# A change to a kernel

A Trainium2 kernel in raw Bass. Each change is traced through the code before it is run; then its result is given, and at the end why.

## The inputs

The reference program's inputs, by name, type and shape:

~~~text
x: float32 [32, 128, 128]
ctx_1024: float32 [32, 128, 128]
L0_attn_W_in: float32 [128, 642]
L0_attn_conv_w: float32 [4, 1, 384]
L0_attn_conv_b: float32 [384]
L0_attn_dt_bias: float32 [2]
L0_attn_A_log: float32 [2]
L0_attn_D: float32 [2]
L0_attn_norm_scale: float32 [256]
L0_attn_W_out: float32 [256, 128]
L0_xattn_wq: float32 [128, 128]
L0_xattn_wk: float32 [128, 128]
L0_xattn_wv: float32 [128, 128]
L0_xattn_wo: float32 [128, 128]
L0_ffn_router_w: float32 [8, 128]
L0_ffn_gate_w: float32 [8, 512, 128]
L0_ffn_up_w: float32 [8, 512, 128]
L0_ffn_down_w: float32 [8, 128, 512]
~~~

## The kernel

This version passes the check below. Parts that the changes do not touch are left out, as marked.

~~~python
from contextlib import ExitStack
import concourse.bass as bass
from concourse import mybir
F32 = mybir.dt.float32
F32R = mybir.dt.float32r
BF16 = mybir.dt.bfloat16
I32 = mybir.dt.int32
ALU = mybir.AluOpType
ACT = mybir.ActivationFunctionType
AX_X = mybir.AxisListType.X
P = 128
EPS = 1e-5
NEG = -30000.0
# ... lines 14 to 23 stand in the diff
    NH = t["L0_attn_D"].shape[0]
    TAPS, _, CC = t["L0_attn_conv_w"].shape
    NS = (CC - DI) // 2
    NPAIR = NB // 2
    assert (S, D, DI, NH, TAPS, NS) == (P, P, 2 * P, 2, 4, 64)
    ZX = DI
    DTC = DI + CC
    x_rows = t["x"].rearrange("b s d -> s b d")
    ctx_rows = t["ctx_1024"].rearrange("b s d -> s b d")
    out_rows = out.rearrange("b s d -> s b d")
    with ExitStack() as ctx:
        own = [ctx]
        def sb(name, shape, dt=F32):
            return own[-1].enter_context(nc.sbuf_tensor(name, shape, dt))
        def sem(name):
            return ctx.enter_context(nc.semaphore(name))
        def sem2(name):
            return [sem(name + "0"), sem(name + "1")]
        bank = [ctx.enter_context(nc.psum_tensor(f"bank{i}", [P, 512], F32)) for i in range(8)]
        ident = sb("ident", [P, P])
        x_nat = sb("x_nat", [P, NB, D])
        minus_half = sb("minus_half", [P, 2])
        eps_pool = sb("eps_pool", [P, 2])
        spare_pool = sb("spare_pool", [1, 1])
        spare_dve = sb("spare_dve", [1, 1])
        xr = [[sb(f"xr{p}{j}", [P, D]) for j in range(2)] for p in range(2)]
# ... lines 50 to 53 left out
        NE = t["L0_ffn_gate_w"].shape[0]
        F = t["L0_ffn_gate_w"].shape[1]
        TOPK = 2
        TOKENS = NB * S
        CAP = TOKENS + P
        WIDE = D + 2
        rw_nat = sb("rw_nat", [NE, D])
        rw_T = sb("rw_T", [P, NE])
        before = sb("before", [P, P], BF16)
        ones_b = sb("ones_b", [P, P], BF16)
        iota_e = sb("iota_e", [P, NE])
        e_base = sb("e_base", [P, NE])
        base = sb("base", [P, NE])
        place = sb("place", [P, NB, TOPK])
        row = [[sb(f"row{p}{k}", [P, 2, WIDE]) for k in range(TOPK)] for p in range(2)]
        x2T = [sb(f"x2T{p}", [P, 2 * S]) for p in range(2)]
        lg = [sb(f"lg{p}", [P, 2, NE]) for p in range(2)]
        top = [sb(f"top{p}", [P, 2, 8]) for p in range(2)]
        top_i = [sb(f"top_i{p}", [P, 2, 8], mybir.dt.uint32) for p in range(2)]
        ex = [sb(f"ex{p}", [P, 2, NE + 1]) for p in range(2)]
        esum = [sb(f"esum{p}", [P, 2]) for p in range(2)]
        top_f = [sb(f"top_f{p}", [P, 2, TOPK]) for p in range(2)]
        hot = [sb(f"hot{p}", [P, 2, TOPK, NE]) for p in range(2)]
        both = [sb(f"both{p}", [P, 2, NE], BF16) for p in range(2)]
        pos = [sb(f"pos{p}", [P, 2, NE]) for p in range(2)]
        picked = [sb(f"picked{p}", [P, 2, TOPK, NE]) for p in range(2)]
        slot_f = [sb(f"slot_f{p}", [P, 2 * TOPK]) for p in range(2)]
# ... lines 81 to 86 stand in the diff
        ones_f = sb("ones_f", [P, 1])
        ones_rows = sb("ones_bf", [3, 2 * P], BF16)
        after = sb("after", [P, P])
        upto = sb("upto", [P, NH, P])
        future = sb("future", [P, NH, P], BF16)
        w_in = sb("w_in", [P, 2 * DI + 2 * NS + NH])
        wz_h = sb("wz_h", [P, DI], F32R)
        wz_l = sb("wz_l", [P, DI], F32R)
        cb = sb("cb", [3, CC])
        cb_part = [sb(f"cb_part{i}", [3, CC], BF16) for i in range(3)]
        cb_rest = sb("cb_rest", [3, CC])
        cb_rows = sb("cb_rows", [3, CC], BF16)
        w_out = sb("w_out", [P, NH, D])
        nscale = sb("nscale", [P, NH])
        a_log = sb("a_log", [P, NH])
        a_neg = sb("a_neg", [P, NH])
        dt_bias = sb("dt_bias", [P, NH])
        d_skip = sb("d_skip", [P, NH])
        d_diag = sb("d_diag", [P, NH, P])
        dt_v = sb("dt_v", [P, NB, NH])
        dt_e = sb("dt_e", [P, NB, NH])
        dt_half = sb("dt_half", [P, NB, NH])
        dt_a = sb("dt_a", [P, NB, NH])
# ... lines 110 to 123 left out
        pr = [[sb(f"pr{p}{j}", [P, D]) for j in range(2)] for p in range(2)]
# ... lines 125 to 129 left out
        wx_nat = {k: sb(f"{k}_nat", [P, D]) for k in ("wq", "wk", "wv", "wo")}
        wx_T = {k: sb(f"{k}_T", [P, D]) for k in ("wq", "wk", "wv", "wo")}
        wo_pad = sb("wo_pad", [P, HG, D])
# ... lines 133 to 136 left out
        a_in = [sb(f"a_in{p}", [P, 2, 2, D]) for p in range(2)]
        a_T = [sb(f"a_T{p}", [P, 2, 2 * S]) for p in range(2)]
        qk_part = [sb(f"qk_part{p}", [P, NPART, 2, 2 * S], BF16) for p in range(2)]
        qk_rest = sb("qk_rest", [P, 2, 2 * S])
        v_pad = [[sb(f"v_pad{p}{j}", [P, HEADS, 32]) for j in range(2)] for p in range(2)]
        mx = [sb(f"mx{j}", [P, HEADS]) for j in range(2)]
        nm_part = [sb(f"nm_part{j}", [P, P // HEADS, HEADS], BF16) for j in range(2)]
        nm_rest = [sb(f"nm_rest{j}", [P, HEADS]) for j in range(2)]
        nm_T = [sb(f"nm_T{j}", [NPART * HEADS, P], BF16) for j in range(2)]
        pT = [sb(f"pT{j}", [P, HG, HG * P]) for j in range(2)]
        att = [sb(f"att{j}", [P, HG * P]) for j in range(2)]
        inv = [sb(f"inv{j}", [P, HG * P]) for j in range(2)]
        scr = [nc.dram_tensor(f"scr{p}", (HEADS, 5, HD, 2, 2 * S), BF16, kind="Internal").ap() for p in range(2)]
        first = ExitStack()
        own.append(first)
        cw = sb("cw", [P, TAPS, CC])
        wconv = sb("wconv", [P, TAPS, CC])
        wconv_h = sb("wconv_h", [P, TAPS, CC], F32R)
        wconv_l = sb("wconv_l", [P, TAPS, CC], F32R)
        xT = sb("xT", [P, NB, S])
        first.close()
        own.pop()
        stack = [[sb(f"stack{p}{s_}", [KROWS, HEADS, 2 * S], BF16) for s_ in range(2)] for p in range(2)]
        early.close()
        own.pop()
        NTILE = TOKENS * TOPK // P + NE
# ... lines 163 to 169 stand in the diff
        start = sb("start", [1, NE + 1])
        coef = sb("coef", [1, NE])
        passed = sb("passed", [1, NTILE, NE])
        passed_c = sb("passed_c", [1, NTILE, NE])
        tile_e = sb("tile_e", [1, NTILE])
# ... lines 175 to 181 stand in the diff
        xs_in = [sb(f"xs_in{q}", [P, WIDE]) for q in range(DEPTH)]
        w_place = [sb(f"w_place{q}", [P, 2]) for q in range(DEPTH)]
        half_x = [sb(f"half_x{q}", [P, D]) for q in range(DEPTH)]
        xeh = [sb(f"xeh{q}", [P, P], F32R) for q in range(DEPTH)]
        xel = [sb(f"xel{q}", [P, P], F32R) for q in range(DEPTH)]
        sg = [sb(f"sg{q}", [P, F]) for q in range(2)]
        hid = [sb(f"hid{q}", [P, F]) for q in range(2)]
        hT = [sb(f"hT{q}", [P, F]) for q in range(2)]
        y_out = [sb(f"y_out{q}", [P, D]) for q in range(DEPTH)]
        part_i = [sb(f"part_i{q}", [P, 1], I32) for q in range(DEPTH)]
        NG = NB // 4
        NQ = 4
        y_in = [sb(f"y_in{q}", [P, TOPK, 4, D]) for q in range(NQ)]
        fin = [sb(f"fin{q}", [P, 4, D]) for q in range(NQ)]
        f_st = [sb(f"f_st{q}", [P, 4, 6]) for q in range(NQ)]
        f_mv = [sb(f"f_mv{q}", [P, 4, 2]) for q in range(NQ)]
        f_ve = [sb(f"f_ve{q}", [P, 4]) for q in range(NQ)]
        f_r = [sb(f"f_r{q}", [P, 4]) for q in range(NQ)]
        f_b = [sb(f"f_b{q}", [P, 4]) for q in range(NQ)]
        f_o = [sb(f"f_o{q}", [P, 4, D]) for q in range(NQ)]
        minus_half4 = sb("minus_half4", [P, 4])
        s_w = sem("weights_loaded")
        s_win = sem("w_in_loaded")
# ... lines 205 to 238 left out
        c3, rw_ld, rw_t, rw_r = sem("consts3"), sem("rw_loaded"), sem("rw_turned"), sem("rw_ready")
        pad_w = sem("pad_rows_written")
        row_c, r_tr, r_T, r_lg = sem("row_copied"), sem("r_tr"), sem("r_T"), sem("r_logits")
        rt, r_ex, r_cnt, r_slot, sc_d = sem("rt_chain"), sem("r_ex"), sem("r_cnt"), sem("r_slot"), sem2("scattered")
        tab = sem("table_chain")
        wn_ld = [sem2(f"wn_ld{k}") for k in range(3)]
        wn_tr, wn_hi, wn_taken = sem("wn_tr"), sem("wn_hi"), [sem(f"wn_taken{k}") for k in range(3)]
        xs_ld = [sem(f"xs_loaded{q}") for q in range(DEPTH)]
        m_tr, m_hi, m_lo, m_g, m_u = (sem(n) for n in ("m_tr", "m_hi", "m_lo", "m_g", "m_u"))
        m_sg, m_hid, m_ht, m_hT, m_o, m_y, m_half = (sem(n) for n in ("m_sg", "m_hid", "m_ht", "m_hT", "m_o", "m_y", "m_half"))
        p_sc = [sem(f"parts_scattered{q}") for q in range(DEPTH)]
        f_ld = [sem(f"f_loaded{q}") for q in range(NQ)]
        f_mom = sem("f_moments")
        f_c, f_v, f_rr, f_bb, f_n, f_w = sem("f_summed"), sem("f_v"), sem("f_rr"), sem("f_bb"), sem("f_n"), [sem(f"f_written{q}") for q in range(NQ)]
        block = ctx.enter_context(nc.Block())
        def hand_over(eng):
            eng.drain().then_inc(early_done, 1)
            eng.wait_ge(early_done, 5)
        turned = ((bank[2], bank[3], bank[4]), (bank[5], bank[6], bank[1]))
        C0 = D
        def wait(eng, s, v):
            if not isinstance(v, int) or v > 0:
                eng.wait_ge(s, v)
        def wait_apart(eng, s, v, written=0):
            eng.wait_ge(s, v)
            if eng is nc.gpsimd:
                wait(eng, spare_w, written)
# ... lines 266 to 278 stand in the diff
                    for step, ahead in steps:
                        i = turn * DEPTH + u + ahead
                        if not isinstance(turn, int) or 0 <= i < NTILE:
                            step(i, (u + ahead) % DEPTH, turn + (u + ahead) // DEPTH)
            rounds(-1)
            rounds(0)
            with eng.Fori(1, NTILE // DEPTH - 1) as turn:
                rounds(turn)
            rounds(NTILE // DEPTH - 1)
            rounds(NTILE // DEPTH)
        def rounds_of_pairs(eng, half):
            def a_round(n, p, turn):
                for j in range(2):
                    half(n, p, turn, j, lambda k: not isinstance(n, int) or 0 <= n + k < NPAIR)
            for n in range(-1, 4):
                a_round(n, n % 2, n // 2)
            with eng.Fori(2, NPAIR // 2 - 1) as i:
                a_round(i * 2, 0, i)
                a_round(i * 2 + 1, 1, i)
            for n in range(NPAIR - 2, NPAIR):
                a_round(n, n % 2, n // 2)
            last_half(half, 0)
        def last_half(half, i):
            n = NPAIR + i // 2
            half(n, n % 2, n // 2, i % 2, lambda k: 0 <= n + k < NPAIR)
# ... lines 304 to 309 left out
        def pairs(eng, body):
            body(0, 0, True, True, 0)
            body(1, 1, True, True, 0)
            with eng.Fori(1, NPAIR // 2 - 1) as i:
                body(i * 2, 0, True, True, i)
                body(i * 2 + 1, 1, True, True, i)
            body(NPAIR - 2, 0, True, False, NPAIR // 2 - 1)
            body(NPAIR - 1, 1, False, False, NPAIR // 2 - 1)
        @block.sync
        def _(sp):
            for g in range(2):
                sp.dma_start(x_nat[:, 4 * g:4 * g + 4, :], x_rows[:, 4 * g:4 * g + 4, :]).then_inc(s_xl[g], 16)
            sp.dma_start(w_in[:, :], t["L0_attn_W_in"]).then_inc(s_win, 16)
            sp.dma_start(cw[:, :, :].rearrange("p k c -> p (k c)"),
                         t["L0_attn_conv_w"].rearrange("k a c -> a (k c)").to_broadcast([P, TAPS * CC])).then_inc(s_w, 16)
            sp.dma_start(cb[:, :], t["L0_attn_conv_b"][None, :].to_broadcast([3, CC])).then_inc(s_w, 16)
            sp.dma_start(w_out[:, :, :], t["L0_attn_W_out"].rearrange("(h p) e -> p h e", p=P)).then_inc(s_w, 16)
            with nc.allow_non_contiguous_dma(reason="256 scales, once"):
                sp.dma_start(nscale[:, :], t["L0_attn_norm_scale"].rearrange("(h p) -> p h", p=P)).then_inc(s_w, 16)
            for dst, name in ((a_log, "A_log"), (dt_bias, "dt_bias"), (d_skip, "D")):
                sp.dma_start(dst[:, :], t["L0_attn_" + name][None, :].to_broadcast([P, NH])).then_inc(s_w, 16)
            for g in range(2, NB // 4):
                sp.dma_start(x_nat[:, 4 * g:4 * g + 4, :], x_rows[:, 4 * g:4 * g + 4, :]).then_inc(s_xl[g], 16)
# ... lines 333 to 338 stand in the diff
                g, q = divmod(h, HG)
                sp.dma_start(wo_pad[32 * q:32 * q + HD, g, :], wx_T["wo"][HD * h:HD * h + HD, :]).then_inc(s_wop, 16)
            def load_a(n, p):
                if isinstance(n, int) and n < 2:
                    sp.wait_ge(ln_d, n + 1)
                else:
                    sp.wait_ge(ln_d, NPAIR)
                    sp.wait_ge(tr_ps, n - 1)
                sp.dma_start(a_in[p][:, 0, :, :], x_nat[:, bass.ds(n * 2, 2), :]).then_inc(a_ld[p], 16)
                sp.dma_start(a_in[p][:, 1, :, :], ctx_rows[:, bass.ds(n * 2, 2), :]).then_inc(a_ld[p], 16)
            def restack(n, p, k):
                sp.wait_ge(q_st, 3 * n + 3)
                w = scr[p]
                for i in range(NPART):
                    sp.dma_start(w[:, i, :, :, :].rearrange("h d a s -> h d (a s)"),
                                 qk_part[p][:, i, :, :].rearrange("q a s -> q (a s)")).then_inc(scr_w[p], 16)
                for i in range(2):
                    sp.dma_start(w[:, NPART + i, :, 1, :], qk_part[p][:, i, 1, :]).then_inc(scr_w[p], 16)
                sp.wait_ge(scr_w[p], k * 80 + 80)
                if not isinstance(n, int) or n >= 2:
                    sp.wait_ge(t_ps, 8 * n - 8)
                for s_ in range(NPART):
                    for a, first in ((0, 0), (1, s_)):
                        sp.dma_start(stack[p][a][24 * s_:24 * s_ + 24, :, :],
                                     w[:, first:first + NPART, :, a, :].rearrange("h i d s -> (i d) h s")).then_inc(st_ld[p], 16)
            load_a(0, 0)
            load_a(1, 1)
            restack(0, 0, 0)
            def half(n, p, turn, j, has):
                if j == 0 and has(0) and has(2):
                    load_a(n + 2, p)
                if j == 1 and has(2):
                    restack(*pair_at(n, p, turn, 2))
            srcs = [t["L0_ffn_gate_w"], t["L0_ffn_up_w"], t["L0_ffn_down_w"]]
            def load_w(k, e):
                wait(sp, wn_tr, (e - 2) * 3 + k + 1)
                if k < 2:
                    src = srcs[k][e:e + 1, :, :].rearrange("e (c f) d -> f (e c) d", c=FC)
                else:
                    src = srcs[k][e:e + 1, :, :].rearrange("e h (c f) -> h (e c) f", c=FC)
                sp.dma_start(w_nat[k][e % 2][:, :, :], src).then_inc(wn_ld[k][e % 2], 16)
            for e in range(2):
                for k in range(3):
                    load_w(k, e)
            rounds_of_pairs(sp, half)
            for i in range(1, 4):
                last_half(half, i)
            hand_over(sp)
# ... lines 387 to 396 stand in the diff
                wait(sp, m_half, i - DEPTH + 1)
                at = sp.value_load(tile_row[0:1, bass.ds(i, 1)], min_val=0, max_val=PAD_ROW + (NE - 1) * P)
                sp.dma_start(xs_in[q][:, :], slots[bass.ds(at, P), :]).then_inc(xs_ld[q], 16)
            tiles(sp, (load_tile, 0))
            for q in range(DEPTH):
                sp.wait_ge(p_sc[q], 16 * NTILE // DEPTH)
            by_token = parts[0:TOKENS * TOPK, :].rearrange("(k m s) d -> s k m d", k=TOPK, s=S)
            def load_y(g):
                wait(sp, f_c, g - NQ + 1)
                for k in range(TOPK):
                    sp.dma_start(y_in[g % NQ][:, k, :, :], by_token[:, k, g * 4:g * 4 + 4, :]).then_inc(f_ld[g % NQ], 16)
            for g in range(NG):
                load_y(g)
            for g in range(NG):
                sp.wait_ge(f_n, g + 1)
                sp.dma_start(out_rows[:, g * 4:g * 4 + 4, :], f_o[g % NQ][:, :, :]).then_inc(f_w[g % NQ], 16)
            for q in range(NQ):
                sp.wait_ge(f_w[q], 16 * NG // NQ)
        @block.gpsimd
        def _(pool):
            written = [0]
            def const(tile, fills, value):
                if written[0]:
                    pool.wait_ge(s_pool, written[0])
                nc.gpsimd.memset(tile, value).then_inc(s_pool, 1)
                for op, base, pattern, cm, fill in fills:
                    written[0] += 1
                    pool.wait_ge(s_pool, written[0])
                    nc.gpsimd.affine_select(out=tile, in_=tile, compare_op=op, fill=fill, base=base,
                                            pattern=pattern, channel_multiplier=cm).then_inc(s_pool, 1)
# ... lines 427 to 439 left out
            assert written[0] == POOL1, written[0]
# ... lines 441 to 443 left out
                const(sel_sum[:, 32 * q:32 * q + 32], [(ALU.not_equal, -(32 * q + HD), [[0, 32]], 1, 1.0)], 0.0)
            const(sel_max[:, :, :], [(ALU.not_equal, -HEADS * i, [[-1, HEADS], [0, P]], 1, 1.0) for i in range(NPART)], 0.0)
            const(mask_q[:, :, :], [(ALU.is_gt, 0, [[0, HG], [1, P]], -1, 0.0)], NEG)
            const(mask_k[:, :, :], [(ALU.is_gt, 0, [[0, HG], [-1, P]], 1, 0.0)], NEG)
            const(wo_pad[:, :, :], [], 0.0)
            for p in range(2):
                for j in range(2):
                    const(v_pad[p][j][:, :, :], [], 0.0)
                    const(v_pad[p][j][:, :, HD:HD + 1], [], 1.0)
            assert written[0] == POOLN, written[0]
            made = [0]
            def const3(ins):
                made[0] += 1
                ins.then_inc(c3, 1)
            def sel3(tile, op, base_, pattern, fill):
                pool.wait_ge(c3, made[0])
                const3(nc.gpsimd.affine_select(out=tile, in_=tile, compare_op=op, fill=fill, base=base_, pattern=pattern,
                                               channel_multiplier=-1))
            const3(nc.gpsimd.memset(before[:, :], 1.0))
            sel3(before[:, :], ALU.is_gt, 0, [[1, P]], 0.0)
            const3(nc.gpsimd.memset(ones_b[:, :], 1.0))
            const3(nc.gpsimd.iota(iota_e[:, :], pattern=[[1, NE]], base=0, channel_multiplier=0, allow_small_or_imprecise_dtypes=True))
# ... lines 466 to 471 stand in the diff
                nc.gpsimd.tensor_tensor(ua[j][:, :, :], upto[:, :, :],
                                        dt_a[:, bass.ds(n * 2 + j, 1), :].rearrange("p b h -> p (b h)")[:, :, None].to_broadcast([P, NH, S]),
                                        ALU.mult).then_inc(ua_r[j], 1)
            def skip_step(n, j):
                pool.wait_ge(w_raw[j], n + 1)
                nc.gpsimd.tensor_tensor(w_sb[j][:, :, :], w_sb[j][:, :, :], d_diag[:, :, :],
                                        ALU.add).then_inc(w_r[j], 1)
            pool.wait_ge(s_dt, 4)
            pool.wait_ge(s_prep, PREP)
            for j in range(2):
                ua_step(0, j)
            def rms_step(n, p):
                pool.wait_ge(o_ev[1], n + 1)
                nc.gpsimd.tensor_tensor(r_gate[p][:, :], ss_eps[p][:, :], minus_half[:, :], ALU.pow).then_inc(rg_r, 1)
            def ln_rstd(n, p, base):
                pool.wait_ge(ln_v, (n + base) * 2 + 2)
                nc.gpsimd.tensor_tensor(v_eps[p][:, :], mv[p][:, :, 1], eps_pool[:, :], ALU.add).then_inc(ln_e, 1)
                pool.wait_ge(ln_e, n + base + 1)
                nc.gpsimd.tensor_tensor(r_ln[p][:, :], v_eps[p][:, :], minus_half[:, :], ALU.pow).then_inc(ln_r, 1)
            def body(n, p, nxt, nxt2, turn):
                for j in range(2):
                    if nxt:
                        ua_step(n + 1, j)
                    skip_step(n, j)
                if not isinstance(n, int) or n:
                    ln_rstd(n - 1, 1 - p, 0)
                rms_step(n, p)
            pairs(pool, body)
            ln_rstd(NPAIR - 1, 1, 0)
# ... lines 501 to 506 stand in the diff
                                             in_=row[p][k][:, j, :], in_offset=None).then_inc(sc_d[p], 16)
            def half(n, p, turn, j, has):
                if j == 0 and has(-1):
                    ln_rstd(n - 1, 1 - p, NPAIR)
                if j == 1 and has(-2):
                    for b in range(2):
                        for k in range(TOPK):
# ... lines 514 to 521 stand in the diff
            for i in range(1, 4):
                last_half(half, i)
            def scatter_parts(i, q, turn):
                wait_apart(pool, m_y, i + 1, i + NPAIR)
                nc.gpsimd.indirect_dma_start(out=parts, out_offset=bass.IndirectOffsetOnAxis(ap=part_i[q][:, 0:1], axis=0),
                                             in_=y_out[q][:, :], in_offset=None).then_inc(p_sc[q], 16)
            tiles(pool, (scatter_parts, 0))
            for g in range(NG):
                pool.wait_ge(f_v, g + 1)
                nc.gpsimd.tensor_tensor(f_r[g % NQ][:, :], f_ve[g % NQ][:, :], minus_half4[:, :], ALU.pow).then_inc(f_rr, 1)
        def dt_products(pe, g):
            pe.wait_ge(s_xT, g + 1)
            for k in range(4):
                m = 4 * g + k
                last = pe.matmul(bank[6][:, NH * m:NH * m + NH], xT[:, m, :], w_in[:, DTC:DTC + NH], start=True, stop=True)
            last.then_inc(s_dtps, 1)
        @block.tensor
        def _(pe):
            pe.wait_ge(s_pool, 10)
            for g in range(NB // 4):
                pe.wait_ge(s_xl[g], 16)
                if g >= 2:
                    pe.wait_ge(s_xT, g - 1)
# ... lines 545 to 561 left out
            def front_tr(n, p, k):
                pe.wait_ge(a_ld[p], k * 32 + 32)
                wait(pe, v_r, n)
                wait(pe, rt, (n - 4) * RT + 1 if not isinstance(n, int) or n >= 4 else 0)
# ... lines 566 to 606 left out
            def seg(n, p, j):
# ... lines 608 to 610 left out
                if isinstance(n, int) and n == 0:
# ... lines 612 to 628 left out
            def oo(n, p, j):
# ... lines 630 to 634 left out
                for h in range(NH):
                    pe.matmul(bank[7][:, 0:D], y_sb[j][:, h, :], w_out[:, h, :], start=(h == 0), stop=(h == 1))
                for h in range(NH):
                    last = pe.matmul(bank[7][:, D:D + 1], sq_sb[j][:, h, :], ones_f[:, :], start=(h == 0), stop=(h == 1))
# ... lines 639 to 643 left out
            def body(n, p, nxt, nxt2, turn):
# ... lines 645 to 652 left out
                else:
                    pe.wait_ge(z_ev, NPAIR)
# ... lines 655 to 713 left out
            def sums(n, j):
                m = n * 2 + j
                pe.wait_ge(att_r, m + 1)
                wait(pe, ln_x, (m + NPAIR * 2))
                if j == 0:
                    wait(pe, rt, (n - 2) * RT + 10 if not isinstance(n, int) or n >= 2 else 0)
                pe.matmul(bank[7][:, :], sel_sum[:, :], att[j][:, :], start=True, stop=True).then_inc(z2_ps, 1)
            def out_proj(n, j):
                m = n * 2 + j
                pe.wait_ge(an_r, m + 1)
                for g in range(HG):
                    last = pe.matmul(bank[7][:, 0:D], att[j][:, g * P:(g + 1) * P], wo_pad[:, g, :], start=(g == 0), stop=(g == HG - 1))
# ... lines 726 to 728 left out
            def turn_x2(n, p):
                pe.wait_ge(row_c, n + 1)
                wait(pe, v_r, n + 4 if not isinstance(n, int) else min(n + 4, NPAIR))
                for j in range(2):
                    last = pe.transpose(bank[0][:, j * P:(j + 1) * P], row[p][0][:, j, 0:D], ident[:, :])
# ... lines 734 to 739 left out
            def counts(n, p):
                pe.wait_ge(rt, n * RT + 8)
                wait(pe, ln_x, 2 * (n + 2) + 2 * NPAIR if not isinstance(n, int) else min(2 * (n + 2), 2 * NPAIR) + 2 * NPAIR)
# ... lines 743 to 792 left out
            pe.wait_ge(c3, C2N)
            rounds_of_pairs(pe, half)
            hand_over(pe)
            def turn_experts(experts):
                for e in experts:
# ... lines 798 to 805 left out
            pe.wait_ge(tab, TABN)
            def turn_tile(i, q, turn):
                pe.wait_ge(xs_ld[q], turn * 16 + 16)
                wait(pe, m_lo, i)
                pe.transpose(bank[0][:, 0:P], xs_in[q][:, 0:D], ident[:, :]).then_inc(m_tr, 1)
            cols = {}
            def find_first(i, q, turn):
                if q == 0:
                    cols[0] = pe.value_load(tile_col[0:1, bass.ds(i, 1)], min_val=0, max_val=(NE - 1) * F)
            def find_others(i, q, turn):
                if q == 0:
                    first = i - 2 if not isinstance(i, int) or i else 0
                    number = DEPTH + 2 if not isinstance(i, int) or i else DEPTH
                    _, got = nc.values_load_multi_w_load_instructions(
                        tile_col[0:1, bass.ds(first, number)], engines=[mybir.EngineType.PE], min_val=0, max_val=(NE - 1) * F,
# ... lines 821 to 823 left out
            def gate_up(i, q, turn):
                mine = w_all[:, 0:4, bass.ds(cols[q], F)]
# ... lines 826 to 837 left out
            def down(i, q, turn):
                last_two = isinstance(i, int) and i >= NTILE - 2
                mine = w_all[:, 4:5, bass.ds(cols[q if last_two else (q + 2) % DEPTH - 2], F)].bitcast(F32)
                pe.wait_ge(m_hT, i + 1)
                wait(pe, m_y, i)
                for c in range(FC):
                    last = pe.matmul(bank[4][:, 0:D], hT[q % 2][:, c * P:(c + 1) * P], mine[:, 0, c * P:(c + 1) * P],
# ... lines 845 to 848 left out
        def _(act):
# ... lines 850 to 856 left out
            def hi(n, p):
                if not isinstance(n, int) or n >= 2:
                    act.wait_ge(x_ps[1], n - 1)
                nc.scalar.activation(xh[p][:, :, TAPS - 1:TAPS - 1 + S], xT[:, bass.ds(n * 2, 2), :], ACT.Copy).then_inc(split_hi, 1)
# ... lines 861 to 873 left out
            def z_copy(n, p):
                act.wait_ge(z_ps, n + 1)
                if not isinstance(n, int) or n >= 2:
# ... lines 877 to 881 left out
            def xdt_step(n, p, j):
                act.wait_ge(x_gated[j], n + 1)
                if not isinstance(n, int) or n >= 2:
                    act.wait_ge(y_ps[j], n - 1)
                for h in range(NH):
                    last = nc.scalar.activation(xdt[p][j][:, h * P:(h + 1) * P], x_s[j][:, h * P:(h + 1) * P], ACT.Copy,
                                                scale=dt_half[:, bass.ds(n * 2 + j, 1), h])
# ... lines 889 to 901 left out
            def first_part(n, p, k):
                act.wait_ge(qk_ps, n + 1)
                if not isinstance(n, int) or n >= 2:
# ... lines 905 to 961 left out
            def copy_row(n, p, turn):
                act.wait_ge(ln_d, NPAIR + n + 1)
                wait(act, sc_d[p], turn * 64)
                for k in range(TOPK):
                    nc.scalar.activation(row[p][k][:, :, 0:D], x_nat[:, bass.ds(n * 2, 2), :], ACT.Copy)
                    last = nc.scalar.activation(row[p][k][:, :, D + 1], place[:, bass.ds(n * 2, 2), k], ACT.Copy)
# ... lines 968 to 981 left out
                if cur:
                    exps(n, j, 1)
                if j == 0 and has(-2):
                    act.wait_ge(r_tr, n - 1)
                    nc.scalar.activation(x2T[p][:, :], bank[0][:, 0:2 * S], ACT.Copy).then_inc(r_T, 1)
                if bef:
                    invert(bn, bj)
                if cur:
                    exps(n, j, 2)
                    exps(n, j, 3)
                if j == 1 and has(-2):
                    act.wait_ge(rt, (n - 2) * RT + 5)
                    nc.scalar.activation(ex[p][:, :, :], ex[p][:, :, :], ACT.Exp).then_inc(r_ex, 1)
                if j == 1 and has(-1):
                    copy_row(*pair_at(n, p, turn, -1))
            act.wait_ge(c3, C2N)
            rounds_of_pairs(act, half)
            hand_over(act)
            def turn_experts(experts):
                for e in experts:
                    for k, dst in enumerate((wg[0], wu[0], wd)):
                        act.wait_ge(wn_tr, e * 3 + k + 1)
# ... lines 1004 to 1011 stand in the diff
                act.wait_ge(m_tr, i + 1)
                wait(act, m_u, i - DEPTH + 1)
                wait(act, m_y, i - DEPTH + 1)
                nc.scalar.activation(xeh[q][:, :], bank[0][:, 0:P], ACT.Copy).then_inc(m_hi, 1)
                nc.scalar.activation(half_x[q][:, :], xs_in[q][:, 0:D], ACT.Copy, scale=0.5).then_inc(m_half, 1)
            def silu(i, q, turn):
                act.wait_ge(m_g, i + 1)
                wait(act, m_hid, i - 1)
                nc.scalar.activation(sg[q % 2][:, :], bank[1][:, :], ACT.Silu).then_inc(m_sg, 1)
            def copy_hT(i, q, turn):
                act.wait_ge(m_ht, i + 1)
                wait(act, m_o, i - 1)
                nc.scalar.activation(hT[q % 2][:, :], bank[3][:, :], ACT.Copy).then_inc(m_hT, 1)
            tiles(act, (hi_tile, 1), (silu, 0), (copy_hT, -1))
            for g in range(NG):
                q = g % NQ
                act.wait_ge(f_bb, g + 1)
                wait(act, f_w[q], g // NQ * 16)
                for b in range(4):
                    last = nc.scalar.activation(f_o[q][:, b, :], fin[q][:, b, :], ACT.Identity, bias=f_b[q][:, b:b + 1],
                                                scale=f_r[q][:, b:b + 1])
                last.then_inc(f_n, 1)
        @block.vector
        def _(dve):
# ... lines 1036 to 1061 left out
            assert made[0] == PREP, made[0]
            def lo(n, p):
                dve.wait_ge(split_hi, n + 1)
                nc.vector.tensor_tensor(xl[p][:, :, TAPS - 1:TAPS - 1 + S], xT[:, bass.ds(n * 2, 2), :],
# ... lines 1066 to 1070 left out
            nc.vector.tensor_tensor(dt_v[:, :, :], bank[6][:, 0:NB * NH].rearrange("p (b h) -> p b h", h=NH),
                                    dt_bias[:, None, :].to_broadcast([P, NB, NH]), ALU.add).then_inc(s_dt, 1)
# ... lines 1073 to 1078 left out
            nc.vector.scalar_tensor_tensor(out=dt_a[:, :, :], in0=dt_v[:, :, :], scalar=-1.0,
                                           in1=a_neg[:, None, :].to_broadcast([P, NB, NH]), op0=ALU.mult,
                                           op1=ALU.mult).then_inc(s_dt, 1)
            def gate_bc(n, p):
                dve.wait_ge(t_bc_r, n + 1)
                if not isinstance(n, int) or n >= 2:
# ... lines 1085 to 1094 left out
            def w_step(n, j):
                dve.wait_ge(e_r[j], n + 1)
                wait(dve, y_ps[j], n)
                nc.vector.scalar_tensor_tensor(out=w_sb[j][:, :, :], in0=e_sb[j][:, :, :], scalar=0.25,
                                               in1=bank[4 + j][:, None, 0:S].to_broadcast([P, NH, S]),
# ... lines 1100 to 1107 left out
            def o_step(n, p, j):
                dve.wait_ge(o_ps[j], n + 1)
                nc.vector.tensor_copy(pr[p][j][:, :], bank[7][:, 0:D])
                nc.vector.tensor_scalar(ss_eps[p][:, j:j + 1], bank[7][:, D:D + 1], EPS, None, ALU.add).then_inc(o_ev[j], 1)
            def ln_stats(n, p, base):
                for j in range(2):
                    dve.wait_ge(ln_x, (n + base) * 2 + j + 1)
                    nc.vector.bn_stats(stats[p][j][:, :], xr[p][j][:, :]).then_inc(ln_s, 1)
                wait_apart(dve, ln_s, (n + base) * 2 + 2)
                for j in range(2):
                    nc.vector.bn_aggr(mv[p][:, j, :], stats[p][j][:, :]).then_inc(ln_v, 1)
            def ln_first(n, p):
                dve.wait_ge(rg_r, n + 1)
                for j in range(2):
                    nc.vector.scalar_tensor_tensor(out=xr[p][j][:, None, :], in0=pr[p][j][:, None, :], scalar=r_gate[p][:, j:j + 1],
                                                   in1=x_nat[:, bass.ds(n * 2 + j, 1), :], op0=ALU.mult, op1=ALU.add).then_inc(ln_x, 1)
                ln_stats(n, p, 0)
            def ln_norm(n, p, base):
                dve.wait_ge(ln_r, n + base + 1)
                for j in range(2):
                    last = nc.vector.tensor_scalar(x_nat[:, bass.ds(n * 2 + j, 1), :], xr[p][j][:, None, :], mv[p][:, j, 0:1],
# ... lines 1129 to 1141 left out
            def body(n, p, nxt, nxt2, turn):
                before_it = not isinstance(n, int) or n
# ... lines 1144 to 1164 left out
            ln_first(NPAIR - 1, 1)
            ln_norm(NPAIR - 1, 1, 0)
# ... lines 1167 to 1190 left out
            def residual(n, p, j):
                m = n * 2 + j
                dve.wait_ge(o2_ps, m + 1)
                nc.vector.tensor_tensor(xr[p][j][:, None, :], x_nat[:, bass.ds(m, 1), :], bank[7][:, None, 0:D], ALU.add).then_inc(ln_x, 1)
            def link(n, at, ins, apart=False):
                ins.then_inc(rt, 1)
                if apart:
                    wait_apart(dve, rt, n * RT + at)
                else:
                    dve.wait_ge(rt, n * RT + at)
            def route_top(n, p):
                dve.wait_ge(r_lg, n + 1)
                link(n, 1, nc.vector.tensor_copy(lg[p][:, :, :], bank[0][:, 2 * S:2 * S + 2 * NE].rearrange("p (b e) -> p b e", e=NE)), apart=True)
                nc.vector.max(top[p][:, 0, :], lg[p][:, 0, :])
                link(n, 2, nc.vector.max(top[p][:, 1, :], lg[p][:, 1, :]), apart=True)
                nc.vector.max_index(top_i[p][:, 0, :], top[p][:, 0, :], lg[p][:, 0, :])
                link(n, 3, nc.vector.max_index(top_i[p][:, 1, :], top[p][:, 1, :], lg[p][:, 1, :]))
                link(n, 4, nc.vector.tensor_tensor(ex[p][:, :, 0:NE], lg[p][:, :, :], top[p][:, :, 0:1].to_broadcast([P, 2, NE]), ALU.subtract))
                link(n, 5, nc.vector.tensor_tensor(ex[p][:, :, NE], top[p][:, :, 1], top[p][:, :, 0], ALU.subtract))
            def route_hot(n, p):
                link(n, 6, nc.vector.tensor_copy(top_f[p][:, :, :], top_i[p][:, :, 0:TOPK]))
                link(n, 7, nc.vector.tensor_tensor(hot[p][:, :, :, :].rearrange("p b k e -> p (b k) e"),
                                                   top_f[p][:, :, :].rearrange("p b k -> p (b k)")[:, :, None].to_broadcast([P, 2 * TOPK, NE]),
                                                   iota_e[:, None, :].to_broadcast([P, 2 * TOPK, NE]), ALU.is_equal))
                link(n, 8, nc.vector.tensor_tensor(both[p][:, :, :], hot[p][:, :, 0, :], hot[p][:, :, 1, :], ALU.add))
            def route_count(n, p):
                dve.wait_ge(r_cnt, n + 1)
                link(n, 9, nc.vector.tensor_tensor(pos[p][:, :, :], bank[7][:, C0:C0 + 2 * NE].rearrange("p (b e) -> p b e", e=NE),
                                                   base[:, None, :].to_broadcast([P, 2, NE]), ALU.add))
                link(n, 10, nc.vector.tensor_tensor(base[:, :], bank[7][:, C0 + 2 * NE:C0 + 3 * NE], base[:, :], ALU.add))
            def route_rows(n, p, turn):
                link(n, 11, nc.vector.tensor_tensor(picked[p][:, :, :, :], hot[p][:, :, :, :],
                                                    pos[p][:, :, None, :].to_broadcast([P, 2, TOPK, NE]), ALU.mult))
                link(n, 12, nc.vector.tensor_reduce(slot_f[p][:, :], picked[p][:, :, :, :].rearrange("p b k e -> p (b k) e"), AX_X, ALU.add))
                dve.wait_ge(r_ex, n + 1)
                link(n, 13, nc.vector.tensor_reduce(esum[p][:, :], ex[p][:, :, 0:NE], AX_X, ALU.add))
                wait(dve, sc_d[p], turn * 64)
                link(n, 14, nc.vector.reciprocal(row[p][0][:, :, D], esum[p][:, :]))
                link(n, 15, nc.vector.tensor_tensor(row[p][1][:, :, D], row[p][0][:, :, D], ex[p][:, :, NE], ALU.mult))
                nc.vector.tensor_copy(slot_i[p][:, :], slot_f[p][:, :]).then_inc(r_slot, 1)
            def half(n, p, turn, j, has):
# ... lines 1232 to 1251 left out
                if j == 1 and has(-1):
                    ln_norm(n - 1, 1 - p, NPAIR)
# ... lines 1254 to 1257 left out
                if j == 0 and has(-2):
                    route_top(n - 2, p)
                    route_hot(n - 2, p)
                if j == 0 and has(-1):
                    ln_stats(n - 1, 1 - p, NPAIR)
            dve.wait_ge(c3, C2N)
            rounds_of_pairs(dve, half)
            hand_over(dve)
            def turn_experts(experts):
                for e in experts:
                    for k, dst in enumerate((wg, wu)):
                        dve.wait_ge(wn_hi, e * 2 + k + 1)
                        nc.vector.tensor_tensor(dst[1][:, e * F:(e + 1) * F], turned[e % 2][k][:, :],
                                                dst[0][:, e * F:(e + 1) * F].bitcast(F32), ALU.subtract).then_inc(wn_taken[k], 1)
            finish_and_turn(half, turn_experts)
            turn_experts(range(3, 5))
            at = [0]
            def link(ins):
                at[0] += 1
                ins.then_inc(tab, 1)
                dve.wait_ge(tab, at[0])
            one = slice(0, 1)
# ... lines 1280 to 1286 stand in the diff
            link(nc.vector.memset(start[:, 0:1], 0.0))
            for e in range(NE):
                link(nc.vector.tensor_tensor(start[:, e + 1:e + 2], start[:, e:e + 1], ntile[:, e:e + 1], ALU.add))
            link(nc.vector.tensor_scalar(coef[:, :], ntile[:, :], -float(P), float(CAP), ALU.mult, ALU.add))
            link(nc.vector.tensor_tensor(passed[:, :, :], start[:, None, 1:NE + 1].to_broadcast([1, NTILE, NE]),
                                         tile_no[:, :, None].to_broadcast([1, NTILE, NE]), ALU.is_le))
            link(nc.vector.tensor_reduce(tile_e[:, :], passed[:, :, :], AX_X, ALU.add))
            link(nc.vector.tensor_tensor(passed_c[:, :, :], passed[:, :, :], coef[:, None, :].to_broadcast([1, NTILE, NE]), ALU.mult))
            link(nc.vector.tensor_reduce(tile_r[:, :], passed_c[:, :, :], AX_X, ALU.add))
            link(nc.vector.scalar_tensor_tensor(out=tile_row[:, :], in0=tile_no[:, :], scalar=float(P), in1=tile_r[:, :],
                                                op0=ALU.mult, op1=ALU.add))
            link(nc.vector.tensor_scalar(tile_col[:, :], tile_e[:, :], float(NE - 1), float(F), ALU.min, ALU.mult))
            assert at[0] == TABN, at
            turn_experts(range(5, NE))
            def lo_tile(i, q, turn):
                dve.wait_ge(m_hi, i + 1)
                wait(dve, m_y, i - DEPTH + 1)
                nc.vector.tensor_copy(w_place[q][:, :], xs_in[q][:, D:D + 2])
                nc.vector.tensor_tensor(xel[q][:, :], bank[0][:, 0:P], xeh[q][:, :].bitcast(F32), ALU.subtract).then_inc(m_lo, 1)
            def mul_up(i, q, turn):
                dve.wait_ge(m_sg, i + 1)
                dve.wait_ge(m_u, i + 1)
                wait(dve, m_ht, i - 1)
                nc.vector.tensor_tensor(hid[q % 2][:, :], sg[q % 2][:, :], bank[2][:, :], ALU.mult).then_inc(m_hid, 1)
            def scale_out(i, q, turn):
# ... lines 1312 to 1315 left out
                nc.vector.scalar_tensor_tensor(out=y_out[q][:, :], in0=bank[4][:, 0:D], scalar=w_place[q][:, 0:1],
# ... lines 1317 to 1369 left out
~~~

## The check

Each version is built for the chip and then run in the instruction-level simulator with its race detector on. The run must end, and the outputs must be finite and agree with the reference within bounds. A version can fail by a data race, a semaphore race, a deadlock, NaN or inf, wrong values, a read of memory that it has not written, or a refusal by the build. The simulator fills memory that was never written with NaN and refuses most reads of bytes that still belong to an earlier tile.

## Change 1, to the kernel above

~~~diff
--- before.py
+++ after.py
@@ -14,10 +14,10 @@
 POOLN = 5 * 2 + 2 + 4 + 4 + 8 + 4 + 4 + 1 + 8
 POOL1 = 18
 PREP = 19
-C2N = 7
+C2N = 9
 C3N = 11
 RT = 15
-TABN = 20
+TABN = 19
 def build(nc, t, out):
     NB, S, D = t["x"].shape
     DI = t["L0_attn_W_out"].shape[0]
@@ -81,6 +81,7 @@
         slot_i = [sb(f"slot_i{p}", [P, 2 * TOPK], I32) for p in range(2)]
         FC = F // P
         w_nat = [[sb(f"w_nat{k}{b}", [P, FC, P]) for b in range(2)] for k in range(3)]
+        pad_rows = sb("pad_rows", [P, 2 * NE, WIDE])
         early = ExitStack()
         own.append(early)
         ident_bf = sb("ident_bf", [P, P], BF16)
@@ -163,7 +164,6 @@
         PAD_ROW = NE * CAP
         slots = nc.dram_tensor("slots", (PAD_ROW + NE * P, WIDE), F32, kind="Internal").ap()
         parts = nc.dram_tensor("parts", (TOKENS * TOPK + 2 * NE * P, D), F32, kind="Internal").ap()
-        pad_rows = sb("pad_rows", [P, 2 * NE, WIDE])
         tile_no = sb("tile_no", [1, NTILE])
         cnt = sb("cnt", [1, NE])
         ntile = sb("ntile", [1, NE])
@@ -175,7 +175,6 @@
         tile_r = sb("tile_r", [1, NTILE])
         tile_col = sb("tile_col", [1, NTILE], I32)
         tile_row = sb("tile_row", [1, NTILE], I32)
-        pad_at = sb("pad_at", [1, NE], I32)
         w_all = sb("w_all", [P, 5, NE * F], F32R)
         wg, wu, wd = (w_all[:, 0, :], w_all[:, 1, :]), (w_all[:, 2, :], w_all[:, 3, :]), w_all[:, 4, :].bitcast(F32)
         DEPTH = 4
@@ -266,13 +265,6 @@
                 nc.gpsimd.tensor_tensor(spare_pool[:, :], minus_half[0:1, 0:1], minus_half[0:1, 0:1], ALU.add).then_inc(spare_w, 1)
             else:
                 nc.vector.memset(spare_dve[:, :], 0.0)
-        def pad_experts(eng, experts):
-            eng.wait_ge(tab, 1)
-            for k in range(2):
-                eng.wait_ge(sc_d[k], 16 * 4 * NPAIR // 2)
-            for e in experts:
-                at = eng.value_load(pad_at[0:1, e:e + 1], min_val=e * CAP, max_val=e * CAP + TOKENS)
-                eng.dma_start(slots[bass.ds(at, P), :], pad_rows[:, e, :]).then_inc(pad_w, 16)
         def tiles(eng, *steps):
             def rounds(turn):
                 for u in range(DEPTH):
@@ -333,6 +325,11 @@
             for k in ("wq", "wk", "wv", "wo"):
                 sp.dma_start(wx_nat[k][:, :], t["L0_xattn_" + k]).then_inc(s_wx, 16)
             sp.dma_start(rw_nat[:, :], t["L0_ffn_router_w"]).then_inc(rw_ld, 16)
+            sp.wait_ge(c3, C2N)
+            for e in range(NE):
+                sp.dma_start(slots[e * CAP:(e + 1) * CAP, :].rearrange("(b p) w -> p b w", p=P),
+                             pad_rows[:, e:e + 1, :].to_broadcast([P, CAP // P, WIDE])).then_inc(pad_w, 16)
+            sp.dma_start(slots[PAD_ROW:PAD_ROW + NE * P, :].rearrange("(b p) w -> p b w", p=P), pad_rows[:, NE:2 * NE, :]).then_inc(pad_w, 16)
             sp.wait_ge(s_wTr, 4)
             sp.wait_ge(s_pool, POOLN)
             for h in range(HEADS):
@@ -387,10 +384,8 @@
             for e in range(2, NE):
                 for k in range(3):
                     load_w(k, e)
-            sp.wait_ge(c3, C3N)
-            sp.dma_start(slots[PAD_ROW:PAD_ROW + NE * P, :].rearrange("(b p) w -> p b w", p=P), pad_rows[:, NE:2 * NE, :]).then_inc(pad_w, 16)
-            pad_experts(sp, range(0, NE // 2))
-            sp.wait_ge(pad_w, 16 * NE + 16)
+            for k in range(2):
+                sp.wait_ge(sc_d[k], 16 * 4 * NPAIR // 2)
             sp.wait_ge(tab, TABN)
             def load_tile(i, q, turn):
                 wait(sp, m_lo, i - DEPTH + 1)
@@ -466,6 +461,8 @@
             const3(nc.gpsimd.iota(e_base[:, :], pattern=[[CAP, NE]], base=0, channel_multiplier=0, allow_small_or_imprecise_dtypes=True))
             const3(nc.gpsimd.iota(base[:, :], pattern=[[CAP, NE]], base=0, channel_multiplier=0, allow_small_or_imprecise_dtypes=True))
             const3(nc.gpsimd.iota(place[:, :, :], pattern=[[S, NB], [TOKENS, TOPK]], base=0, channel_multiplier=1, allow_small_or_imprecise_dtypes=True))
+            const3(nc.gpsimd.memset(pad_rows[:, :, 0:D + 1], 0.0))
+            const3(nc.gpsimd.iota(pad_rows[:, :, D + 1], pattern=[[P, 2 * NE]], base=TOKENS * TOPK, channel_multiplier=1, allow_small_or_imprecise_dtypes=True))
             assert made[0] == C2N
             def ua_step(n, j):
                 wait(pool, sg_ps[j], n)
@@ -501,6 +498,8 @@
             pool.drain().then_inc(early_done, 1)
             def scatter(n, p, j, k):
                 if j == 0 and k == 0:
+                    if isinstance(n, int) and n == 0:
+                        pool.wait_ge(pad_w, 16 * (NE + 1))
                     pool.wait_ge(r_slot, n + 1)
                     wait_apart(pool, row_c, n + 1, n)
                 nc.gpsimd.indirect_dma_start(out=slots, out_offset=bass.IndirectOffsetOnAxis(ap=slot_i[p][:, 2 * j + k:2 * j + k + 1], axis=0),
@@ -514,8 +513,6 @@
                             scatter(n - 2, p, b, k)
             rounds_of_pairs(pool, half)
             pool.wait_ge(early_done, 5)
-            const3(nc.gpsimd.memset(pad_rows[:, :, 0:D + 1], 0.0))
-            const3(nc.gpsimd.iota(pad_rows[:, :, D + 1], pattern=[[P, 2 * NE]], base=TOKENS * TOPK, channel_multiplier=1, allow_small_or_imprecise_dtypes=True))
             const3(nc.gpsimd.iota(tile_no[:, :], pattern=[[1, NTILE]], base=0, channel_multiplier=0, allow_small_or_imprecise_dtypes=True))
             const3(nc.gpsimd.memset(minus_half4[:, :], -0.5))
             assert made[0] == C3N
@@ -1004,8 +1001,6 @@
                         nc.scalar.activation(dst[:, e * F:(e + 1) * F], turned[e % 2][k][:, :], ACT.Copy).then_inc(wn_hi if k < 2 else wn_taken[2], 1)
             finish_and_turn(half, turn_experts)
             turn_experts(range(3, 5))
-            act.wait_ge(c3, C3N)
-            pad_experts(act, range(NE // 2, NE))
             turn_experts(range(5, NE))
             nc.scalar.preload_act_table_set("silu_and_others")
             def hi_tile(i, q, turn):
@@ -1280,7 +1275,6 @@
             ROUND = float(2 ** 23)
             dve.wait_ge(rt, NPAIR * RT)
             dve.wait_ge(c3, C3N)
-            link(nc.vector.tensor_copy(pad_at[:, :], base[one, :]))
             link(nc.vector.tensor_tensor(cnt[:, :], base[one, :], e_base[one, :], ALU.subtract))
             link(nc.vector.tensor_scalar(ntile[:, :], cnt[:, :], 1.0 / P, (P - 1) / (2.0 * P), ALU.mult, ALU.add))
             link(nc.vector.tensor_scalar(ntile[:, :], ntile[:, :], ROUND, ROUND, ALU.add, ALU.subtract))
~~~

### Trace

1. Hunks in order.
 - Constants: C2N 7→9, TABN 20→19; C3N stays 11.
 - `pad_rows` moves from the late region to the persistent one, ahead of `early`. `pad_at` goes.
 - `pad_experts` goes, with its waits on `tab`, `sc_d` and its dynamic DMAs into `slots`.
 - SP gains, near its start, `sp.wait_ge(c3, C2N)`, NE broadcast DMAs into `slots` and the PAD_ROW DMA, all on `pad_w`.
 - SP's late part loses the `c3`, `pad_experts` and `pad_w` waits and gains two `sc_d` waits.
 - Pool makes `pad_rows` before the C2N assertion instead of after `early_done`. `scatter` gains a `pad_w` wait.
 - ACT loses `act.wait_ge(c3, C3N)` and its pads. DVE loses the link that fills `pad_at`.

2. Constants against code. Do the `c3` counts hold? `made` was 7 at the C2N assertion and gains one memset and one iota, so it is 9. Later only `tile_no` and `minus_half4` follow, giving 11 = C3N. For `tab`, the printed links are cnt, ntile, ntile rounding (3), the start memset (1), NE adds, and coef, passed, tile_e, passed_c, tile_r, tile_row, tile_col (7). With the old total 20 including `pad_at`, NE is 8 and the new total is 3+1+8+7 = 19. `assert at[0] == TABN` holds.

3. Can SP's early wait block for ever? Pool reaches the ninth increment after its `const` calls, which wait on `s_pool` for its own increments, and `sel3`, which waits on `c3` for its own. SP already had `sp.wait_ge(s_pool, POOLN)` a few lines later, so Pool reaches POOLN without SP's later DMAs. From POOLN to C2N only `pool.wait_ge(c3, made[0])` is printed; `pool.wait_ge(s_dt, 4)` comes after. The x, weight and router loads were issued before the new wait. There is no cycle.

4. Are the source bytes whole? WIDE = D+2 = 130. The memset covers columns 0..128, and the iota covers column 129. Their bytes are disjoint, and SP waits for 9, the last `c3` increment of that group. Consecutive Pool instructions are no barrier between the Q7 cores by the Trainium skill's GPSIMD page, but each increment comes at its instruction's completion and neither instruction reads the other's output. SP needs both counts and gets them.

5. The broadcast DMA. Destination: `slots[e*CAP:(e+1)*CAP, :]` viewed as p b w, CAP = TOKENS + P, so CAP/P = NB+1 blocks. Source [P,1,130] broadcast to [P, NB+1, 130]. Shapes agree. Dim 0 of the SBUF side is the partition; the repeat is a step of 0 in a middle dim of the source. The Trainium skill's DMA page allows a source to repeat and asks only that destination elements be named once, which they are. Runs are 520 bytes; per engine there are about 8·(NB+1) descriptors, far below 65,535 (NB = 32 would give 264). The last DMA covers NE·P rows from `pad_rows[:, NE:2*NE, :]`, a disjoint range. Nine DMAs × 16 = 144 = 16·(NE+1), a full count, so sharing one semaphore is harmless here.

6. Do scatters follow the pads? `rounds_of_pairs` runs n = -1..3 as Python integers. `has(-2)` is first true at n=2, p=0, j=1; this calls `scatter(0, 0, 0, 0)`, so `isinstance(n, int) and n == 0` is true and Pool waits for 144. Every later scatter (n=1, the loop, NPAIR-1) is behind that wait on Pool's queue. Pad writes are complete before any token row is written, so no pad can overwrite a token. The pad DMAs depend on nothing that Pool does after C2N, so this wait ends.

7. Does SP read `slots` in order, now that its own `pad_w` wait is gone? SP waits for both `sc_d[k]` at 16·4·NPAIR/2 = 32·NPAIR. Each parity has NPAIR/2 pairs of 4 scatters, 64 per pair, hence 32·NPAIR: all of them. Each scatter was issued after Pool saw 144 on `pad_w`. The chain pad landed → Pool wait → scatter landed → SP wait orders both kinds of write before `load_tile`.

8. Are the values the same? Row e·CAP + b·P + p holds zeros, weight 0, and place TOKENS·TOPK + e·P + p. Suppose expert e has 300 tokens: it has 3 tiles, the last starting at e·CAP+256, rows 44..127 of it untouched by tokens. Their places are TOKENS·TOPK + e·P + 44..127, each once. A full window of P rows holds each residue once, so no index repeats in one indirect scatter, and experts differ by e·P. With 256 tokens there are two tiles and no pad is read. With TOKENS tokens the last is e·CAP+TOKENS-1, inside CAP. Tiles beyond the total use `coef` sums: row = NE·CAP + (t − total)·P, served by the PAD_ROW rows, places up to TOKENS·TOPK + 2·NE·P − 1, the last row of `parts`. All rows that tiles load are written.

9. Removed waits on ACT. Did anything else lean on them? ACT's later work is `turn_experts(range(5, NE))` on `wn_tr`, then `hi_tile` on `m_tr`, whose source PE transposed after `xs_ld`. Late buffers that ACT writes are covered by `hand_over(act)`. It does not write `row` after the pairs, and reads neither `tile_no` nor `minus_half4`. Removing them exposes no printed access. DVE retains `dve.wait_ge(c3, C3N)` before `tile_no`, and `cnt` reads `base` after `dve.wait_ge(rt, NPAIR * RT)`. Pool itself uses `minus_half4` after `f_v`, behind that DVE wait.

10. Lifetime of `pad_rows`. It was in the late region, so an early write there would have struck early buffers. It now sits after `w_nat` and before `own.append(early)`, so neither early nor late tensors share its bytes. The late sum falls by the small `pad_at`. The early peak grows by 2·8·130·4 = 8320 bytes per partition. Several early allocations are left out (110 to 123, 125 to 129, 133 to 136), so the total cannot be formed; this stays a build risk.

11. Semaphore races: `c3` is raised by Pool alone, in queue order; `pad_w` has one waiter at the full total, where SP and ACT both raised it before. The `sc_d` waits inside loops still use turn·64, unchanged.

12. Weighing. No fault follows from the printed lines. The riskiest new access is the prefill of regions that token scatters later write; `pool.wait_ge(pad_w, 16 * (NE + 1))` before scatter 0 closes it, and the `sc_d` waits carry the order to SP's reads. What remains is the 8320-byte growth of the early peak. The forecast is a pass.

Verdict before the run: it passes the check (chance of passing: 88 in 100).

### Result

The version passed the check. It also gave the right result on a Trainium2 chip.

## Why change 1 passed

A near version failed with a data race:

~~~text
RaceCondition: Single-core race (core 0)
WRITE(parts) without proper synchronization with prior op WRITE(parts) that updates parts_scattered0 to 288, but this WRITE only waited on parts_scattered0 >= 272. Both are SDMA packets (numbered per (queue, engine) ring, over the whole run, in the order their producers registered them): prior is packets on SWDGE queue 0 (qPoolDynamic) engines 0,4,8,12 (#132 on engine 0); current is packets on SWDGE queue 0 (qPoolDynamic) engines 0,4,8 (#133 on engine 0): the two DMAs spray these bytes over their engines differently (or the simulator does not know which engine moves which byte of one of them,  [cut]
[cut]
~~~

From that version to this one (the hunks that bear on the fault; 2 others are left out):

~~~diff
--- before.py
+++ after.py
@@ -82,6 +82,5 @@
         FC = F // P
         w_nat = [[sb(f"w_nat{k}{b}", [P, FC, P]) for b in range(2)] for k in range(3)]
-        PADS = 16
-        pad_rows = sb("pad_rows", [P, PADS, WIDE])
+        pad_rows = sb("pad_rows", [P, 2 * NE, WIDE])
         early = ExitStack()
         own.append(early)
@@ -330,7 +327,8 @@
             sp.dma_start(rw_nat[:, :], t["L0_ffn_router_w"]).then_inc(rw_ld, 16)
             sp.wait_ge(c3, C2N)
-            by_pads = slots.rearrange("(p i r) w -> p i r w", p=P, r=PADS)
-            for i in range(NPADS):
-                sp.dma_start(by_pads[:, i, :, :], pad_rows[:, :, :]).then_inc(pad_w, 16)
+            for e in range(NE):
+                sp.dma_start(slots[e * CAP:(e + 1) * CAP, :].rearrange("(b p) w -> p b w", p=P),
+                             pad_rows[:, e:e + 1, :].to_broadcast([P, CAP // P, WIDE])).then_inc(pad_w, 16)
+            sp.dma_start(slots[PAD_ROW:PAD_ROW + NE * P, :].rearrange("(b p) w -> p b w", p=P), pad_rows[:, NE:2 * NE, :]).then_inc(pad_w, 16)
             sp.wait_ge(s_wTr, 4)
             sp.wait_ge(s_pool, POOLN)
@@ -465,5 +463,5 @@
             const3(nc.gpsimd.iota(place[:, :, :], pattern=[[S, NB], [TOKENS, TOPK]], base=0, channel_multiplier=1, allow_small_or_imprecise_dtypes=True))
             const3(nc.gpsimd.memset(pad_rows[:, :, 0:D + 1], 0.0))
-            const3(nc.gpsimd.iota(pad_rows[:, :, D + 1], pattern=[[1, PADS]], base=TOKENS * TOPK, channel_multiplier=PADS, allow_small_or_imprecise_dtypes=True))
+            const3(nc.gpsimd.iota(pad_rows[:, :, D + 1], pattern=[[P, 2 * NE]], base=TOKENS * TOPK, channel_multiplier=1, allow_small_or_imprecise_dtypes=True))
             assert made[0] == C2N
             def ua_step(n, j):
~~~

The easiest thing to break was the place number stored in each padding row, because `scatter_parts` uses it as a row index into `parts`, and scatters of different tiles may be in flight together.

The line that keeps it right is the iota with `pattern=[[P, 2 * NE]]` and `channel_multiplier=1`, together with the per-expert fill. Row e·CAP + b·P + p carries TOKENS·TOPK + e·P + p. Only an expert's last tile reads its padding, and within 128 rows each p occurs once. Surplus tiles, at most NE of them, each take their own block from `pad_rows[:, NE:2 * NE, :]`. So no two scatters name the same row of `parts`.

The near version used `channel_multiplier=PADS` and copied the same 16 rows per partition NPADS times through `"(p i r) w -> p i r w"`. Long runs of `slots` then repeated 16 places, both inside a tile and across tiles. Its message shows two SWDGE writes to `parts`, one raising `parts_scattered0` to 288 and one that waited only for 272. They are likely padding rows of neighbouring tiles; the message names no tiles.

The rule comes from the message and from the Trainium skill's DMA page: two DMAs that write the same bytes need a completion wait between them, and scatter indices must be unique within one DMA.

The order of fill, scatter and load holds through `pool.wait_ge(pad_w, 16 * (NE + 1))` and SP's `sc_d` waits.

The trace in hindsight. The forecast was right. Step 8 decided it: it showed unique places within a scatter and across experts and surplus tiles, which is what the near version lost. Step 12 ranked the prefill order as the riskiest access instead.

Step 9 is false where it says ACT "does not write `row` after the pairs". `copy_row` for pair NPAIR-1 needs n = NPAIR with j = 1, while `rounds_of_pairs` stops at `last_half(half, 0)`, so that write comes after `hand_over(act)`. It is harmless, since `row` is a persistent buffer and Pool waits on `row_c`.

The result settles step 10's open space doubt, the 8320 bytes added to the early peak, which rested on left-out allocations. Step 3 leaned on partly left-out Pool constants; the run shows no deadlock there.

To carry over. When padding rows carry scatter indices and their fill pattern changes, work out the index of every padding row that each tile can load, and check that it is unique within one scatter and across all scatters that no wait orders.
